# A change to a kernel

A Trainium2 kernel in raw Bass. Each change is traced through the code before it is run; then its result is given, and at the end why.

## The inputs

The reference program's inputs, by name, type and shape:

~~~text
x: float32 [4, 256, 256]
ctx_2048: float32 [4, 64, 256]
g_xattn: float32 [1]
g_ffn: float32 [1]
L0_xattn_ln_w: float32 [256]
L0_xattn_ln_b: float32 [256]
L0_xattn_wq: float32 [2048, 256]
L0_xattn_wq_scale: float32 []
L0_xattn_q_in_scale: float32 [256]
L0_xattn_wqx: float32 [2048, 256]
L0_xattn_wqx_scale: float32 []
L0_xattn_qx_in_scale: float32 [256]
L0_xattn_wk: float32 [1024, 256]
L0_xattn_wk_scale: float32 []
L0_xattn_k_in_scale: float32 [256]
L0_xattn_wv: float32 [1024, 256]
L0_xattn_wv_scale: float32 []
L0_xattn_v_in_scale: float32 [256]
L0_xattn_w_kv_x: float32 [2048, 256]
L0_xattn_qln_w: float32 [128]
L0_xattn_qln_b: float32 [128]
L0_xattn_kln_w: float32 [128]
L0_xattn_kln_b: float32 [128]
L0_xattn_qxln_w: float32 [128]
L0_xattn_qxln_b: float32 [128]
L0_xattn_kxln_w: float32 [128]
L0_xattn_kxln_b: float32 [128]
L0_xattn_wproj: float32 [256, 4096]
L0_xattn_proj_w_scale: float32 []
L0_xattn_proj_in_scale: float32 []
L0_xattn_proj_smooth: float32 [4096]
L0_ffn_w_router: float32 [256, 8]
L0_ffn_w1: float32 [8, 256, 176]
L0_ffn_w2: float32 [8, 176, 256]
L0_ffn_w3: float32 [8, 256, 176]
L0_ffn_ws1: float32 [256, 352]
L0_ffn_ws2: float32 [352, 256]
L0_ffn_ws3: float32 [256, 352]
~~~

## The kernel

This version passes the check below. Parts that the changes do not touch are left out, as marked.

~~~python
from contextlib import ExitStack
import concourse.bass as bass
from concourse import mybir
F32 = mybir.dt.float32
F16 = mybir.dt.float16
BF16 = mybir.dt.bfloat16
U16 = mybir.dt.uint16
ALU = mybir.AluOpType
ACT = mybir.ActivationFunctionType
AX = mybir.AxisListType.X
P = 128
B, S, H = 4, 256, 256
SC = 64
D = 128
G = 8
NT = B * S // P
C = H // P
ITEMS = B * G
EPS = 1e-5
LNB = 5
GW = (LNB + 1) * D
RING = 4
SLOT = 4 * H
NW = 16
NP = 8
MAGIC = 1.5 * 2.0 ** 30
TOP = 448.0 / 256.0
NUDGE = 1.0 + 2.0 ** -12
E, F, FS = 8, 176, 352
FT = (E * F + FS + P - 1) // P
FTAIL = E * F + FS - (FT - 1) * P
UW = 3 * H
EARLY = RING - 1
# ... lines 34 to 37 left out
def build(nc, x, ctxT, wall, wp, vecs, scal, wr, ffn, t1, t3, t2, consts, sel, out):
    with ExitStack() as ctx:
        def sb(name, shape, dt):
            return ctx.enter_context(nc.sbuf_tensor(name, shape, dt))
        def sem(name):
            return ctx.enter_context(nc.semaphore(name))
        x_sb = sb("x_sb", [P, NT * H], F32)
        cst = sb("cst", [P, 2 * P + E], F32)
        ident, centre, rev = cst[:, 0:P], cst[:, P:2 * P], cst[:, 2 * P:2 * P + E]
# ... lines 47 to 52 left out
        phi = sb("phi", [P, G * 4 * H], F16)
        plo = sb("plo", [P, G * 4 * H], BF16)
        ring = sb("ring", [P, RING, SLOT], F32)
        xq = sb("xq", [P, 4, C, B * S], F16)
        kxhi = sb("kxhi", [P, B, G, SC], F16)
        kxlo = sb("kxlo", [P, B, G, SC], BF16)
        vxhi = sb("vxhi", [SC, B * G * D], F16)
        vxlo = sb("vxlo", [SC, B * G * D], BF16)
        wr_sb = sb("wr_sb", [P, C * E], F32)
        wrhi = sb("wrhi", [P, C * E], F16)
        wrlo = sb("wrlo", [P, C * E], BF16)
        stage = sb("stage", [P, 2048], F32)
        xn = sb("xn", [P, 2, 2 * LNB * D], F32)
        q32 = sb("q32", [P, LNB * S], F32)
        flat_sq = sb("sq", [P, 2 * LNB * D], F32)
# ... lines 68 to 76 left out
        inv8 = sb("inv8", [P, 8], F32)
        sm8 = sb("sm8", [P, 4 * G], F32)
        aff = sb("aff", [P, 8], F32)
        tmp8 = sb("tmp8", [P, 4 * G], F32)
        var = sb("var", [P, 2 * LNB], F32)
        rstd = sb("rstd", [P, 2 * LNB], F32)
        negmax = sb("negmax", [P, 8], F32)
        rsum = sb("rsum", [P, 8], F32)
        rinv = sb("rinv", [P, 8], F32)
# ... lines 86 to 100 stand in the diff
            return late[:, at[0] - cols:at[0]]
        prob = cut(1024)
        pT = cut(1024)
        probx = cut(256)
        qk = cut(LNB * S // 2).bitcast(F16)
        yq = cut(512).bitcast(BF16)
# ... lines 107 to 112 stand in the diff
        vuse = sb("vuse", [P, 2, 2, D], F32)
        mhi = xq[:, 0, :, :]
        mlo = xq[:, 1, :, :].bitcast(BF16)
        silu = xq[:, 2, 0, :].bitcast(F32), xq[:, 2, 1, :].bitcast(F32)
        hmid = xq[:, 3, 0, :].bitcast(F32), xq[:, 3, 1, :].bitcast(F32)
        hfull = prob[:, 0:512], prob[:, 512:1024]
        hhi = [pT[:, 256 * u:256 * u + 256].bitcast(F16) for u in range(2)]
        hlo = [pT[:, 512 + 256 * u:768 + 256 * u].bitcast(BF16) for u in range(2)]
        combT = q32[0:2 * E + 1, 640:1152].bitcast(F16)
        r_s, r_a, r_o1, r_o2, r_s2 = (q32[:, NT * E * n:NT * E * (n + 1)].rearrange("p (n e) -> p n e", n=NT) for n in range(5))
        r_m = q32[:, 320:352].rearrange("p (m n) -> p m n", m=4)
        comb = q32[:, 352:352 + NT * (E + 1)].bitcast(F16).rearrange("p (n e) -> p n e", n=NT)
        ps = ctx.enter_context(nc.psum_tensor("ps", [P, 8, 512], F32))
# ... lines 126 to 132 stand in the diff
            exp_done xexp_done sq_done vraw_done aff_done pT_done pxThi_done y_done
            max_done xmax_done red_done var_done xn_done qhi_done khi_done pxTlo_done yx_done clip_done round_done catq_done acc_done rinv_done
            pow_done pn_done pxn_done qlo_done klo_done vuse_done
            f_zero f_hi f_lo f_bn f_ve f_rs f_x1 f_T f_hiT f_loT f_rt f_sig f_r f_combT_ps f_combT
            f_h1 f_h3 f_cb f_silu f_t f_h f_hhi f_hlo f_down f_out""".split()
        s = {n: sem(n) for n in names}
        ld_raw = [sem(f"ld_raw{n}") for n in range(RING)]
# ... lines 140 to 146 stand in the diff
            v = w[:, :].rearrange("p (c g n) -> p c g n", c=C, g=G)
            if k < 2:
                return v[:, c, 2 * m:2 * m + 2, 256 * k:256 * k + 256]
            return v[:, c, 4 * m:4 * m + 4, 512 + 128 * (k - 2):640 + 128 * (k - 2)]
# ... lines 151 to 163 left out
        def _(sp):
            sp.dma_start(x_sb[:, :].rearrange("p (n d) -> p n d", n=NT), x.rearrange("(n p) d -> p n d", p=P)).then_inc(s["ld_x"], 16)
            sp.dma_start(vec[:, :], vecs).then_inc(s["ld_small"], 16)
            sp.dma_start(sca[:, :], scal.to_broadcast([P, 8])).then_inc(s["ld_small"], 16)
            sp.dma_start(cst[:, :], consts).then_inc(s["ld_small"], 16)
            for n in range(NW + NP):
                if n >= RING:
                    m = n - RING
                    if m < NW:
                        sp.wait_ge(s["wps"], 2 * m + 2)
                    else:
                        sp.wait_ge(s["raw_used_hi"], m - NW + 1)
# ... lines 176 to 191 stand in the diff
                    sp.wait_ge(s["raw_used_lo"], NP - RING + q + 1)
                else:
                    sp.wait_ge(s["f_hi"], q - RING + 1)
                    sp.wait_ge(s["f_lo"], q - RING + 1)
                slot = ring[:, q % RING, 0:UW]
                if j < FT - 1:
                    sp.dma_start(slot, ffn[:, j * UW:(j + 1) * UW]).then_inc(s["ffn_in"], 16)
                else:
                    sp.dma_start(slot[:, 0:H].rearrange("p (c f) -> p c f", c=C)[:, :, 0:FTAIL], t1.rearrange("(c p) f -> p c f", p=P)).then_inc(s["ffn_in"], 16)
                    sp.dma_start(slot[:, H:2 * H].rearrange("p (c f) -> p c f", c=C)[:, :, 0:FTAIL], t3.rearrange("(c p) f -> p c f", p=P)).then_inc(s["ffn_in"], 16)
                    sp.dma_start(slot[0:FTAIL, 2 * H:3 * H], t2).then_inc(s["ffn_in"], 16)
                sp.wait_ge(s["ffn_in"], loaded(j))
            for h in range(2):
                sp.wait_ge(s["f_out"], 2 * h + 2)
                sp.dma_start(out.rearrange("(n p) d -> p n d", p=P)[:, 4 * h:4 * h + 4, :],
                             x_sb[:, :].rearrange("p (n d) -> p n d", n=NT)[:, 4 * h:4 * h + 4, :]).then_inc(s["st_out"], 16)
            sp.wait_ge(s["st_out"], 32)
        @block.tensor
        def _(pe):
            def mm(o, lhsT, rhs, start, stop, **k):
                return nc.tensor.matmul(o, lhsT, rhs, start=start, stop=stop, **k)
            def split3(o, ahi, alo, bhi, blo, start, stop):
                mm(o, ahi, bhi, start, False)
                mm(o, ahi, blo, False, False)
# ... lines 216 to 263 stand in the diff
                        last = mm(o, lhsT, wlo[:, bass.ds(gc + (c * G * GW + col), w)], False, c == C - 1)
                if t == 1:
                    last.then_inc(s["qkv_ps"], 1)
            def transpose_heads(par, first, heads, tile_step):
                for h in range(heads):
                    for t in range(2):
                        blk = first + h + t * tile_step
                        last = nc.tensor.transpose(bank(7, P, h * S + t * P), xn[:, par, blk * D:(blk + 1) * D], ident)
                last.then_inc(s["T_ps"], 1)
            def transpose_q(i, par):
                wait(pe, "xn_done", i + 1)
# ... lines 275 to 279 left out
            def transpose_key(i, par):
                wait(pe, "aff_done", 3 * i + 2)
                transpose_heads(par, 8, 1, 1)
# ... lines 283 to 336 left out
            def item(i, par, first=False, project_next=True, transpose_next=True):
# ... lines 338 to 351 left out
                prob_transposes(i)
                wait(pe, "pxn_done", i + 1)
                if transpose_next:
                    transpose_key(i + 1, 1 - par)
# ... lines 356 to 373 stand in the diff
                item(2 * j, 0)
                item(2 * j + 1, 1)
            item(ITEMS - 2, 0, project_next=False)
            item(ITEMS - 1, 1, project_next=False, transpose_next=False)
            cross_values(ITEMS - 1)
            def input_transposes(h, banks):
                pe.wait_ge(s["f_x1"], 4 * h + 4)
                for c in range(C):
# ... lines 382 to 404 left out
            def spread(h, j, par):
                tok = slice(512 * h, 512 * h + 512)
                mm(bank(4 + par), sel_sb[:, bass.ds(j * P, P)], combT[:, tok], True, True).then_inc(s["f_cb"], 1)
# ... lines 408 to 453 left out
        def _(act):
            def copy(o, i, **k):
                return nc.scalar.activation(o, i, ACT.Identity, **k)
            act.wait_ge(s["ld_small"], 48)
            nc.scalar.activation(gate[:, :], sca[:, 6:8], ACT.Tanh).then_inc(s["gates_ready"], 1)
            act.wait_ge(s["vecs_ready"], 1)
# ... lines 460 to 505 stand in the diff
                    if n == 2:
                        wait(act, "klo_done", i)
                    else:
                        wait(act, "qlo_done", 2 * i + n - 1)
                    wait(act, "T_ps", 3 * i + n + 1)
                    copy(q32[:, at_:at_ + cols], bank(7, cols), scale=aff[:, 2 * n:2 * n + 1], bias=aff[:, 2 * n + 1:2 * n + 2]).then_inc(s["aff_done"], 1)
            def softmax(i):
                wait(act, "max_done", i + 1)
                wait(act, "pT_ps", 2 * i)
                for n in range(4):
                    last = nc.scalar.activation(prob[:, n * S:(n + 1) * S], bank(3 + n // 2, S, (n % 2) * S), ACT.Exp,
                                                bias=negmax[:, n:n + 1], accum_out=rsum[:, n:n + 1])
                last.then_inc(s["exp_done"], 1)
            def cross_softmax(i):
                wait(act, "xmax_done", i + 1)
                wait(act, "pxT_ps", i)
                for n in range(4):
                    last = nc.scalar.activation(probx[:, n * SC:(n + 1) * SC], bank(5, SC, n * SC), ACT.Exp,
                                                bias=negmax[:, 4 + n:5 + n], accum_out=rsum[:, 4 + n:5 + n])
                last.then_inc(s["xexp_done"], 1)
            def prob_out(i):
                wait(act, "O_ps", i)
                for tc in range(2):
                    wait(act, "pT_ps", 2 * i + tc + 1)
                    copy(pT[:, tc * 512:(tc + 1) * 512], bank(3 + tc)).then_inc(s["pT_done"], 1)
            def cross_prob_out(i):
                wait(act, "Ox_ps", i)
                wait(act, "pxT_ps", i + 1)
                copy(pxThi[:, :], bank(5, 512, 0, SC)).then_inc(s["pxThi_done"], 1)
            def quantise_in(i):
                wait(act, "O_ps", i + 1)
                wait(act, "round_done", 2 * i - 1)
                col = held(act, (i % G) * 4)
# ... lines 539 to 561 left out
            def weight_heads(j):
                wait(act, "ffn_in", loaded(j))
                if isinstance(j, int) and j == FT - 1:
                    act.wait_ge(s["f_zero"], 2)
                    src, dst = ring_slot(EARLY), whi[:, j * UW:(j + 1) * UW]
                    copy(dst[:, 0:2 * H].rearrange("p (n f) -> p n f", n=4)[:, :, 0:FTAIL], src[:, 0:2 * H].rearrange("p (n f) -> p n f", n=4)[:, :, 0:FTAIL])
                    copy(dst[0:FTAIL, 2 * H:], src[0:FTAIL, 2 * H:]).then_inc(s["f_hi"], 1)
                else:
                    q = j if isinstance(j, int) and j < EARLY else j + 1
                    copy(whi[:, bass.ds(j * UW, UW)], ring_slot(q)).then_inc(s["f_hi"], 1)
            def proj_split(n):
                act.wait_ge(ld_raw[n % RING], 16 * ((NW + n) // RING + 1))
# ... lines 574 to 587 stand in the diff
            item(ITEMS - 2, 0, project_next=False)
            item(ITEMS - 1, 1, project_next=False, transpose_next=False)
            def input_heads(h, banks):
                for c in range(C):
                    act.wait_ge(s["f_T"], 2 * h + c + 1)
                    copy(mhi[:, c, 512 * h:512 * h + 512], bank(banks[c])).then_inc(s["f_hiT"], 1)
# ... lines 594 to 596 left out
            nc.scalar.activation(r_s[:, :, :].rearrange("p n e -> p (n e)"), bank(5, NT * E), ACT.Sigmoid).then_inc(s["f_sig"], 1)
            def hidden(k, par, tile=None):
# ... lines 599 to 605 left out
                copy(hhi[par], hfull[par]).then_inc(s["f_hhi"], 1)
# ... lines 607 to 617 left out
        def _(dve):
            V = nc.vector
            def layer_stats(src, bn_name, ve_name, base, first=0, end=NT):
                for n in range(first, end):
                    V.bn_stats(bn[:, n, :], src[:, n * H:(n + 1) * H]).then_inc(s[bn_name], 1)
                for n in range(first, end):
                    dve.wait_ge(s[bn_name], base + n - first + 1)
                    last = V.bn_aggr(mv[:, n, :], bn[:, n, :])
                last.then_inc(s[bn_name], 1)
                dve.wait_ge(s[bn_name], base + end - first + 1)
                V.tensor_scalar(ve[:, first:end], mv[:, first:end, 1], EPS, None, ALU.add).then_inc(s[ve_name], 1)
            V.memset(mhalf[:, :], -0.5).then_inc(s["mhalf_set"], 1)
            dve.wait_ge(s["ld_x"], 16)
            layer_stats(x_sb, "bn_done", "ve_done", 0)
            dve.wait_ge(s["ld_small"], 48)
            V.tensor_copy(ident16[:, :], ident).then_inc(s["consts16"], 1)
# ... lines 634 to 636 left out
            V.tensor_copy(aff[:, 4:8], vec[:, V_AFF + 4:V_AFF + 8]).then_inc(s["vecs_ready"], 1)
            V.tensor_scalar(tmp8[:, 0:8], vec[:, V_IN:V_IN + 8], 256.0, None, ALU.mult).then_inc(s["consts16"], 1)
            dve.wait_ge(s["consts16"], 2)
            V.reciprocal(inv8[:, :], tmp8[:, 0:8]).then_inc(s["consts16"], 1)
            dve.wait_ge(s["consts16"], 3)
            V.tensor_scalar(tmp8[:, :], vec[:, V_SMOOTH:V_SMOOTH + 4 * G], 256.0, None, ALU.mult).then_inc(s["consts16"], 1)
            dve.wait_ge(s["consts16"], 4)
            V.reciprocal(sm8[:, :], tmp8[:, :]).then_inc(s["consts16"], 1)
            dve.wait_ge(s["gates_ready"], 1)
# ... lines 646 to 652 stand in the diff
                src = x1 if r else x_sb
# ... lines 654 to 706 stand in the diff
                    last = V.tensor_copy(kxhi[:, 2 * m + r, :, :], src[:, r])
                last.then_inc(s["kx_hi"], 1)
                dve.wait_ge(s["kx_hi"], m + 1)
# ... lines 710 to 729 stand in the diff
                wait(dve, ("scores", "xscores")[n], i)
                cols = slice(512 * n, 512 * n + 512)
                V.tensor_copy(qk[:, cols], q32[:, cols]).then_inc(s["qhi_done"], 1)
            def key_heads_and_tails(i):
                wait(dve, "aff_done", 3 * i + 3)
                V.tensor_copy(qk[:, 1024:1280], q32[:, 1024:1280]).then_inc(s["khi_done"], 1)
                wait(dve, "khi_done", i + 1)
                V.tensor_tensor(qklo[:, 1024:1280], q32[:, 1024:1280], qk[:, 1024:1280], ALU.subtract).then_inc(s["klo_done"], 1)
            def maxima(i):
                wait(dve, "scores", i + 1)
                V.tensor_reduce(negmax[:, 0:4], ps[:, 3:5, :].rearrange("p a (t s) -> p (a t) s", t=2), AX, ALU.max, negate=True).then_inc(s["max_done"], 1)
            def cross_maxima(i):
                wait(dve, "xscores", i + 1)
                V.tensor_reduce(negmax[:, 4:8], bank(5, 4 * SC).rearrange("p (a s) -> p a s", a=4), AX, ALU.max, negate=True).then_inc(s["xmax_done"], 1)
# ... lines 744 to 750 left out
            def cross_tail(i):
                wait(dve, "pxThi_done", i + 1)
                V.tensor_tensor(pxTlo[:, :], bank(5, 512, 0, SC), pxThi[:, :], ALU.subtract).then_inc(s["pxTlo_done"], 1)
            def accumulate(i):
# ... lines 755 to 757 left out
                V.scalar_tensor_tensor(v, bank(6), pscale[:, 0:1], v, ALU.mult, ALU.add).then_inc(s["acc_done"], 1)
            def cross_out(i):
# ... lines 760 to 762 left out
                V.tensor_tensor(yq[:, 512:1024].rearrange("p (h n) -> p h n", h=2), bank(7).rearrange("p (h n) -> p h n", h=2), inv, ALU.mult).then_inc(s["yx_done"], 1)
# ... lines 764 to 772 left out
            def item(i, par, first=False, project_next=True, transpose_next=True):
# ... lines 774 to 798 left out
                elif transpose_next:
                    dve.wait_ge(s["acc_done"], (B - 1) * G)
# ... lines 801 to 804 left out
            def moe_input(first, end):
                for n in range(first, end):
                    V.tensor_scalar(stage[:, n * H:(n + 1) * H], x_sb[:, n * H:(n + 1) * H], mv[:, n, 0:1], rs8[:, n:n + 1],
                                    ALU.subtract, ALU.mult).then_inc(s["f_x1"], 1)
            def weight_tails(j):
                wait(dve, "f_hi", split_count(j))
                if isinstance(j, int) and j == FT - 1:
                    src, hi, lo = ring_slot(EARLY), whi[:, j * UW:(j + 1) * UW], wlo[:, j * UW:(j + 1) * UW]
                    a, b_, c_ = (v[:, 0:2 * H].rearrange("p (n f) -> p n f", n=4)[:, :, 0:FTAIL] for v in (lo, src, hi))
                    V.tensor_tensor(a, b_, c_, ALU.subtract)
                    V.tensor_tensor(lo[0:FTAIL, 2 * H:], src[0:FTAIL, 2 * H:], hi[0:FTAIL, 2 * H:], ALU.subtract).then_inc(s["f_lo"], 1)
# ... lines 816 to 837 stand in the diff
            item(ITEMS - 2, 0, project_next=False)
            item(ITEMS - 1, 1, project_next=False, transpose_next=False)
            cross_out(ITEMS - 1)
            round_out(ITEMS - 1)
            def input_tails(h, banks):
                for c in range(C):
                    dve.wait_ge(s["f_hiT"], 2 * h + c + 1)
                    cols = slice(512 * h, 512 * h + 512)
                    V.tensor_tensor(mlo[:, c, cols], bank(banks[c]), mhi[:, c, cols], ALU.subtract).then_inc(s["f_loT"], 1)
# ... lines 847 to 882 left out
            def hidden(k, par, tile=None):
# ... lines 884 to 888 left out
                V.tensor_tensor(hfull[par], bank(4 + par), hmid[par], ALU.mult).then_inc(s["f_h"], 1)
# ... lines 890 to 892 left out
                V.tensor_tensor(hlo[par], hfull[par], hhi[par], ALU.subtract).then_inc(s["f_hlo"], 1)
            for h in range(2):
# ... lines 895 to 904 left out
                for r in range(2):
                    v = x_sb[:, (2 * h + r) * 512:(2 * h + r + 1) * 512]
                    V.scalar_tensor_tensor(v, bank(6 + r), gate[:, 1:2], v, ALU.mult, ALU.add).then_inc(s["f_out"], 1)
        @block.gpsimd
        def _(pool):
            PL = nc.gpsimd
            pool.wait_ge(s["mhalf_set"], 1)
            for r in range(2):
                pool.wait_ge(s["ve_done"], r + 1)
                if r:
                    pool.wait_ge(s["x1_done"], NT)
                PL.tensor_tensor(rs8[:, :], ve[:, :], mhalf[:, 0:NT], ALU.pow).then_inc(s["rs_done"], 1)
            for m in range(2):
                pool.wait_ge(s["ve_done"], 3 + m)
                if m:
                    pool.wait_ge(s["kx_xn"], m)
# ... lines 921 to 926 stand in the diff
            def query_tails(i, n):
                wait(pool, "qhi_done", 2 * i + n + 1)
                cols = slice(512 * n, 512 * n + 512)
                PL.tensor_tensor(qklo[:, cols], q32[:, cols], qk[:, cols], ALU.subtract).then_inc(s["qlo_done"], 1)
            def copy_v(i, par):
                PL.tensor_scalar(vuse[:, par, :, :], vraw[:, par, :, :], 1.0, 1.0, ALU.mult, ALU.mult).then_inc(s["vuse_done"], 1)
# ... lines 933 to 938 left out
            def normalise_cross_probs(i):
                wait(pool, "rinv_done", 2 * i + 2)
                px = probx.rearrange("p (n t) -> p n t", n=4)
                PL.tensor_tensor(px, px, rinv[:, 4:8].unsqueeze(2).to_broadcast([P, 4, SC]), ALU.mult).then_inc(s["pxn_done"], 1)
            def item(i, par, project_next=True, transpose_next=True):
                normalise_probs(i)
                if transpose_next:
                    wait(pool, "vraw_done", i + 2)
# ... lines 947 to 949 left out
                if project_next:
                    power(i + 2)
                if transpose_next:
# ... lines 953 to 963 stand in the diff
                item(2 * j, 0)
                item(2 * j + 1, 1)
            item(ITEMS - 2, 0, project_next=False)
            pool.wait_ge(s["qkv_ps"], ITEMS)
            for w in (whi, wlo):
                PL.memset(w[:, (FT - 1) * UW:FT * UW], 0.0).then_inc(s["f_zero"], 1)
            pool.wait_ge(s["f_ve"], 1)
            PL.tensor_tensor(rs8[:, 0:MID], ve[:, 0:MID], mhalf[:, 0:MID], ALU.pow).then_inc(s["f_rs"], 1)
            item(ITEMS - 1, 1, project_next=False, transpose_next=False)
            pool.wait_ge(s["f_ve"], 2)
            PL.tensor_tensor(rs8[:, MID:NT], ve[:, MID:NT], mhalf[:, MID:NT], ALU.pow).then_inc(s["f_rs"], 1)
_SCALARS = ['L0_xattn_wq_scale', 'L0_xattn_wqx_scale', 'L0_xattn_wk_scale', 'L0_xattn_wv_scale',
            'L0_xattn_proj_w_scale', 'L0_xattn_proj_in_scale', 'g_xattn', 'g_ffn']
def kernel(**inputs):
    import numpy as _np
    import concourse.bacc as _bacc
# ... lines 980 to 986 stand in the diff
    vecs = _np.concatenate(
        [cols(a[f"xattn_{k}_in_scale"], C) for k in ("q", "qx", "k", "v")] + [cols(a["xattn_ln_w"], C), cols(a["xattn_ln_b"], C)]
        + [cols(a[f"xattn_{k}ln_{p}"], 1) for k in ("q", "qx", "k", "kx") for p in "wb"] + [smooth], axis=1)
    scal = _np.concatenate([a[k.replace("L0_", "")].reshape(1, 1) for k in _SCALARS], axis=1)
    w1, w3 = (_np.concatenate([a[f"ffn_{e}"].transpose(1, 0, 2).reshape(H, E * F), a[f"ffn_{sh}"]], axis=1) for e, sh in (("w1", "ws1"), ("w3", "ws3")))
    w2 = _np.concatenate([a["ffn_w2"].reshape(E * F, H), a["ffn_ws2"]])
# ... lines 993 to 1009 left out
~~~

## The check

Each version is built for the chip and then run in the instruction-level simulator with its race detector on. The run must end, and the outputs must be finite and agree with the reference within bounds. A version can fail by a data race, a semaphore race, a deadlock, NaN or inf, wrong values, a read of memory that it has not written, or a refusal by the build. The simulator fills memory that was never written with NaN and refuses most reads of bytes that still belong to an earlier tile. The race detector takes semaphore waits and drains, with what follows from them, as order. Queue order serves between TensorE's matmuls and transposes, except in the row-tile case below; on another engine it does not order a compute instruction's write after an earlier compute instruction's read, whatever the distance. It also counts as data races, when nothing orders them, two engines on one PSUM bank and 32-partition quadrant, reads included; two matmuls from different row tiles of one tiling mode into one bank and quadrant; and two Pool instructions in which different Q7 cores both read or both write the same 16 partitions, the cores being counted from each operand's start partition. A wait on an engine's compute instruction covers its earlier compute instructions. Most reads of SBUF or PSUM bytes last written under another tensor's name are refused, padding included.

## Change 1, to the kernel above

~~~diff
--- before.py
+++ after.py
@@ -86,15 +86,13 @@
         kvhi = late[:, 0:2048].bitcast(F16).rearrange("p (c n) -> p c n", c=C)
         kvlo = late[:, 2048:4096].bitcast(BF16).rearrange("p (c n) -> p c n", c=C)
         cT = q32[:, 0:512].rearrange("p (c n) -> p c n", c=C)
-        chi = q32[:, 512:768].bitcast(F16).rearrange("p (c n) -> p c n", c=C)
-        clo = q32[:, 768:1024].bitcast(BF16).rearrange("p (c n) -> p c n", c=C)
-        vshi = stage[:, 0:1024].bitcast(F16).rearrange("p (m n) -> p m n", m=2)
-        vslo = stage[:, 1024:2048].bitcast(BF16).rearrange("p (m n) -> p m n", m=2)
+        vshi = phi[:, 0:2048].rearrange("p (m n) -> p m n", m=2)
+        vslo = plo[:, 0:2048].rearrange("p (m n) -> p m n", m=2)
+        kxn = xq[:, 0:2, :, :].rearrange("p a c n -> p (a c n)").bitcast(F32)
         lnT = stage[:, :].rearrange("p (c n) -> p c n", c=C)
         x1 = xn[:, :, :].rearrange("p a b -> p (a b)")[:, 0:NT * H]
-        flat_xn = xn[:, :, :].rearrange("p a b -> p (a b)")
-        y1 = flat_sq[:, 0:512].bitcast(BF16)
-        h1 = flat_sq[:, 512:1024].bitcast(F16)
+        y1 = [flat_sq[:, 512 * u:512 * u + 512].bitcast(BF16) for u in range(2)]
+        h1 = [x1[:, 512 * u:512 * u + 512].bitcast(F16) for u in range(2)]
         at = [0]
         def cut(cols):
             at[0] += cols
@@ -107,6 +105,7 @@
         hq = cut(512).bitcast(F16)
         qklo = sb("qklo", [P, LNB * S], BF16)
         catq = sb("catq", [P, 4, S], F16)
+        chi, clo = catq[:, 0:C, :], catq[:, C:2 * C, :].bitcast(BF16)
         pxThi = sb("pxThi", [SC, 2 * S], F16)
         pxTlo = sb("pxTlo", [SC, 2 * S], BF16)
         vraw = sb("vraw", [P, 2, 2, D], F32)
@@ -126,7 +125,7 @@
         def bank(n, cols=512, first=0, rows=P):
             return ps[0:rows, n, first:first + cols]
         names = """ld_x ld_small ld_ctx ld_vx st_out ffn_in
-            consts16 mhalf_set vecs_ready gates_ready bn_done ve_done rs_done x1_done lnT_ps lnT_sb quant
+            consts16 mhalf_set y1_done vecs_ready gates_ready bn_done ve_done rs_done x1_done lnT_ps lnT_sb quant
             wps whi_done wlo_done raw_used_hi raw_used_lo ctx_hi ctx_lo kv_ps kx_sq kx_var kx_pow kx_xn vx_hi vx_lo
             kxT_ps kx_aff kx_hi kx_lo
             scores xscores qkv_ps T_ps pT_ps pxT_ps O_ps Ox_ps proj_ps
@@ -140,7 +139,8 @@
         def wait(eng, name, v):
             if not isinstance(v, int) or v > 0:
                 eng.wait_ge(s[name] if isinstance(name, str) else name, v)
-        KINDS = [0] * 4 + [1] * 4 + [2] * 2 + [3] * 2 + [4] * 2 + [5] * 2
+        KINDS = [4] * 2 + [5] * 2 + [0] * 4 + [1] * 4 + [2] * 2 + [3] * 2
+        W_BANK = [m if m < 8 else m % 4 for m in range(2 * NW)]
         def w_dest(w, n, c):
             k = KINDS[n]
             m = n - KINDS.index(k)
@@ -176,16 +176,17 @@
                         sp.wait_ge(s["raw_used_lo"], m - NW + 1)
                 src = wall[:, n * SLOT:(n + 1) * SLOT] if n < NW else wp[:, (n - NW) * SLOT:(n - NW + 1) * SLOT]
                 sp.dma_start(ring[:, n % RING, :], src).then_inc(ld_raw[n % RING], 16)
+                if n == 13:
+                    sp.wait_ge(s["vx_hi"], 2)
+                    sp.wait_ge(s["vx_lo"], 2)
+                    for b in range(B):
+                        rows = slice(SC * (b % 2), SC * (b % 2) + SC)
+                        sp.dma_start(vxhi[:, b * G * D:(b + 1) * G * D], vshi[rows, b // 2, :]).then_inc(s["ld_vx"], 16)
+                        sp.dma_start(vxlo[:, b * G * D:(b + 1) * G * D], vslo[rows, b // 2, :]).then_inc(s["ld_vx"], 16)
                 if n == 3:
                     sp.dma_start(cT, ctxT.rearrange("(c p) t -> p c t", p=P)).then_inc(s["ld_ctx"], 16)
                     sp.dma_start(wr_sb[:, :].rearrange("p (c e) -> p c e", c=C), wr.rearrange("(c p) e -> p c e", p=P)).then_inc(s["ld_ctx"], 16)
                     sp.dma_start(sel_sb[:, :], sel).then_inc(s["ld_ctx"], 16)
-            sp.wait_ge(s["vx_hi"], 2)
-            sp.wait_ge(s["vx_lo"], 2)
-            for b in range(B):
-                rows = slice(SC * (b % 2), SC * (b % 2) + SC)
-                sp.dma_start(vxhi[:, b * G * D:(b + 1) * G * D], vshi[rows, b // 2, :]).then_inc(s["ld_vx"], 16)
-                sp.dma_start(vxlo[:, b * G * D:(b + 1) * G * D], vslo[rows, b // 2, :]).then_inc(s["ld_vx"], 16)
             for q, j in enumerate(ORDER):
                 if q < RING:
                     sp.wait_ge(s["raw_used_hi"], NP - RING + q + 1)
@@ -216,48 +217,64 @@
                 return mm(o, alo, bhi, False, stop)
             def ln_transposes():
                 pe.wait_ge(s["x1_done"], 2 * NT)
+                pe.wait_ge(s["kx_aff"], 2)
+                pe.wait_ge(s["vx_lo"], 2)
                 for c in range(C):
                     for n in range(NT):
                         last = nc.tensor.transpose(bank(4 + 2 * c + n // 4, P, (n % 4) * P), x1[:, n * H + c * P:n * H + (c + 1) * P], ident)
                         if n % 4 == 3:
                             last.then_inc(s["lnT_ps"], 1)
-            pe.wait_ge(s["ld_small"], 48)
-            for n in range(NW):
+            def weight_product(n):
                 pe.wait_ge(ld_raw[n % RING], 16 * (n // RING + 1))
                 right = ident if KINDS[n] in (3, 5) else centre
                 for c in range(C):
                     m = 2 * n + c
-                    if m >= 4:
-                        pe.wait_ge(s["wlo_done"], m - 3)
+                    if m >= 8:
+                        users = [u for u in range(m) if W_BANK[u] == W_BANK[m]]
+                        pe.wait_ge(s["wlo_done"], users[-1] + 1)
                     for k in range(4):
-                        last = mm(bank(m % 4, P, k * P), ring[:, n % RING, k * H + c * P:k * H + (c + 1) * P], right, True, True)
+                        last = mm(bank(W_BANK[m], P, k * P), ring[:, n % RING, k * H + c * P:k * H + (c + 1) * P], right, True, True)
                     last.then_inc(s["wps"], 1)
-                if n == 7:
-                    ln_transposes()
-            pe.wait_ge(s["ctx_hi"], 1)
-            pe.wait_ge(s["ctx_lo"], 1)
-            pe.wait_ge(s["whi_done"], 2 * NW)
-            pe.wait_ge(s["wlo_done"], 2 * NW)
-            pe.wait_ge(s["lnT_sb"], 4)
-            for m in range(2):
-                for n in range(4):
+            def context_products(m):
+                if m == 0:
+                    pe.wait_ge(s["ctx_hi"], 1)
+                    pe.wait_ge(s["ctx_lo"], 1)
+                    pe.wait_ge(s["wlo_done"], 8)
+                else:
+                    pe.wait_ge(s["vx_lo"], m)
+                for n in (2, 3, 0, 1):
+                    if n == 0:
+                        wait(pe, "kx_aff", m)
                     for c in range(C):
-                        last = split3(bank(4 * m + n), chi[:, c, m * P:(m + 1) * P], clo[:, c, m * P:(m + 1) * P],
+                        last = split3(bank(4 + n), chi[:, c, m * P:(m + 1) * P], clo[:, c, m * P:(m + 1) * P],
                                       kvhi[:, c, n * 512:(n + 1) * 512], kvlo[:, c, n * 512:(n + 1) * 512], c == 0, c == C - 1)
                 last.then_inc(s["kv_ps"], 1)
-            for m in range(2):
+            def context_transposes(m):
                 pe.wait_ge(s["kx_xn"], m + 1)
                 for g in range(G):
-                    last = nc.tensor.transpose(bank(4 * m + g // 4, P, (g % 4) * P), flat_xn[:, m * 1024 + g * P:m * 1024 + (g + 1) * P], ident)
+                    last = nc.tensor.transpose(bank(4 + g // 4, P, (g % 4) * P), kxn[:, m * 1024 + g * P:m * 1024 + (g + 1) * P], ident)
                 last.then_inc(s["kxT_ps"], 1)
-            def project(i, t):
-                if t == 0:
+            pe.wait_ge(s["ld_small"], 48)
+            for n in range(NW):
+                weight_product(n)
+                if n == 5:
+                    context_products(0)
+                if n == 6:
+                    context_transposes(0)
+                if n == 7:
+                    context_products(1)
+                if n == 9:
+                    context_transposes(1)
+                if n == 10:
+                    ln_transposes()
+            def project(i, t, base=0):
+                if t == 0 and base == 0:
                     wait(pe, "xn_done", i)
                     wait(pe, "vraw_done", i)
                 tok = held(pe, (i // G) * S + t * P)
                 gc = held(pe, (i % G) * GW)
                 for kind, col, w in ((0, 0, 256), (2, 512, 128), (1, 256, 256), (3, 640, 128)):
-                    o = bank(t, w, col) if col < 512 else bank(2, w, 256 * t + col - 512)
+                    o = bank(base + t, w, col) if col < 512 else bank(base + 2, w, 256 * t + col - 512)
                     for c in range(C):
                         lhsT = xq[:, kind, c, bass.ds(tok, P)]
                         mm(o, lhsT, whi[:, bass.ds(gc + (c * G * GW + col), w)], c == 0, False)
@@ -356,18 +373,17 @@
                 cross_prob_transposes()
                 values(i, par)
             pe.wait_ge(s["quant"], 8)
-            pe.wait_ge(s["kx_xn"], 2)
-            pe.wait_ge(s["vx_lo"], 2)
-            pe.wait_ge(s["kx_aff"], 2)
+            pe.wait_ge(s["wlo_done"], 2 * NW)
             project(0, 0)
             project(0, 1)
+            project(1, 0, 3)
+            project(1, 1, 3)
             transpose_q(0, 0)
             transpose_qx(0, 0)
             transpose_key(0, 0)
-            project(1, 0)
-            project(1, 1)
-            pe.wait_ge(s["kx_lo"], 2)
             pe.wait_ge(s["ld_vx"], 16 * 2 * B)
+            pe.wait_ge(s["xn_done"], 2)
+            pe.wait_ge(s["vraw_done"], 2)
             item(0, 0, first=True)
             item(1, 1)
             with pe.Fori(1, ITEMS // 2 - 1) as j:
@@ -460,46 +476,53 @@
             def w_evacuate(n):
                 for c in range(C):
                     act.wait_ge(s["wps"], 2 * n + c + 1)
-                    src = bank((2 * n + c) % 4)
+                    src = bank(W_BANK[2 * n + c])
                     k = KINDS[n]
                     if k < 4:
                         o = w_dest(whi, n, c)
                         src = src.rearrange("p (g w) -> p g w", g=o.shape[1])
                         last = copy(o, src, scale=wscale[:, 2 * k + c:2 * k + c + 1])
                     else:
-                        last = copy(kvhi[:, c, (n - 12) * 512:(n - 11) * 512], src)
+                        last = copy(kvhi[:, c, n * 512:(n + 1) * 512], src)
                     last.then_inc(s["whi_done"], 1)
+            def context_squares(m):
+                act.wait_ge(s["kv_ps"], m + 1)
+                wait(act, "kx_var", m)
+                nc.scalar.activation(flat_sq[:, 0:1024], ps[:, 4:6, :].rearrange("p a b -> p (a b)"), ACT.Square, scale=D ** -0.5).then_inc(s["kx_sq"], 1)
+                copy(vshi[:, m, :], ps[:, 6:8, :].rearrange("p a b -> p (a b)")).then_inc(s["vx_hi"], 1)
+            def context_affine(m):
+                act.wait_ge(s["kxT_ps"], m + 1)
+                wait(act, "kx_lo", m)
+                copy(q32[:, 0:1024], ps[:, 4:6, :].rearrange("p a b -> p (a b)"), scale=aff[:, 6:7], bias=aff[:, 7:8]).then_inc(s["kx_aff"], 1)
             for n in range(NW):
                 w_evacuate(n)
+                if n == 1:
+                    act.wait_ge(s["ld_ctx"], 48)
+                    copy(chi, cT).then_inc(s["ctx_hi"], 1)
+                    copy(wrhi[:, :], wr_sb[:, :]).then_inc(s["ctx_hi"], 1)
+                if n == 5:
+                    context_squares(0)
+                if n == 6:
+                    context_affine(0)
                 if n == 7:
+                    context_squares(1)
+                if n == 9:
+                    context_affine(1)
+                if n == 10:
                     for c in range(C):
                         for h in range(2):
                             act.wait_ge(s["lnT_ps"], 2 * c + h + 1)
                             copy(lnT[:, c, 512 * h:512 * h + 512], bank(4 + 2 * c + h), scale=vec[:, V_LNW + c:V_LNW + c + 1],
                                  bias=vec[:, V_LNB + c:V_LNB + c + 1]).then_inc(s["lnT_sb"], 1)
-                if n == 8:
-                    act.wait_ge(s["ld_ctx"], 48)
-                    copy(chi, cT).then_inc(s["ctx_hi"], 1)
-                    copy(wrhi[:, :], wr_sb[:, :]).then_inc(s["ctx_hi"], 1)
-            act.wait_ge(s["quant"], 8)
-            for m in range(2):
-                act.wait_ge(s["kv_ps"], m + 1)
-                wait(act, "kx_var", m)
-                nc.scalar.activation(flat_sq[:, 0:1024], ps[:, 4 * m:4 * m + 2, :].rearrange("p a b -> p (a b)"), ACT.Square, scale=D ** -0.5).then_inc(s["kx_sq"], 1)
-                copy(vshi[:, m, :], ps[:, 4 * m + 2:4 * m + 4, :].rearrange("p a b -> p (a b)")).then_inc(s["vx_hi"], 1)
-            for m in range(2):
-                act.wait_ge(s["kxT_ps"], m + 1)
-                wait(act, "kx_lo", m)
-                copy(q32[:, 0:1024], ps[:, 4 * m:4 * m + 2, :].rearrange("p a b -> p (a b)"), scale=aff[:, 6:7], bias=aff[:, 7:8]).then_inc(s["kx_aff"], 1)
-            def squares(i):
+            def squares(i, base=0):
                 wait(act, "qkv_ps", i + 1)
-                nc.scalar.activation(flat_sq[:, 0:8 * D], ps[:, 0:2, :].rearrange("p a b -> p (a b)"), ACT.Square, scale=D ** -0.5)
+                nc.scalar.activation(flat_sq[:, 0:8 * D], ps[:, base:base + 2, :].rearrange("p a b -> p (a b)"), ACT.Square, scale=D ** -0.5)
                 nc.scalar.activation(flat_sq[:, 8 * D:10 * D].rearrange("p (t d) -> p t d", t=2),
-                                     bank(2).rearrange("p (t d) -> p t d", t=2)[:, :, 0:D], ACT.Square, scale=D ** -0.5).then_inc(s["sq_done"], 1)
-            def copy_v(i, par):
+                                     bank(base + 2).rearrange("p (t d) -> p t d", t=2)[:, :, 0:D], ACT.Square, scale=D ** -0.5).then_inc(s["sq_done"], 1)
+            def copy_v(i, par, base=0):
                 wait(act, "qkv_ps", i + 1)
                 wait(act, "vuse_done", i - 1)
-                copy(vraw[:, par, :, :], bank(2).rearrange("p (t d) -> p t d", t=2)[:, :, D:2 * D]).then_inc(s["vraw_done"], 1)
+                copy(vraw[:, par, :, :], bank(base + 2).rearrange("p (t d) -> p t d", t=2)[:, :, D:2 * D]).then_inc(s["vraw_done"], 1)
             def affine(i, parts):
                 for n in parts:
                     cols, at_ = ((512, 0), (512, 512), (256, 1024))[n]
@@ -574,14 +597,22 @@
                 copy(phi[:, n * SLOT:(n + 1) * SLOT], ring[:, n % RING, :]).then_inc(s["raw_used_hi"], 1)
             squares(0)
             copy_v(0, 0)
-            act.wait_ge(s["kx_lo"], 2)
-            affine(0, (0, 1, 2))
-            squares(1)
-            copy_v(1, 1)
-            for n in range(NP):
-                proj_split(n)
+            act.wait_ge(s["ld_vx"], 16 * 2 * B)
+            proj_split(0)
+            act.wait_ge(s["red_done"], 1)
+            squares(1, 3)
+            copy_v(1, 1, 3)
+            proj_split(1)
+            affine(0, (0,))
+            proj_split(2)
+            affine(0, (1, 2))
+            proj_split(3)
             item(0, 0)
+            proj_split(4)
+            proj_split(5)
             item(1, 1)
+            proj_split(6)
+            proj_split(7)
             with act.Fori(1, ITEMS // 2 - 1) as j:
                 item(2 * j, 0)
                 item(2 * j + 1, 1)
@@ -646,7 +677,7 @@
             V.tensor_scalar(pscale[:, :], sca[:, 4:5], sca[:, 5:6], 256.0, ALU.mult, ALU.mult).then_inc(s["consts16"], 1)
             dve.wait_ge(s["consts16"], 6)
             V.tensor_scalar(pscale[:, :], pscale[:, :], gate[:, 0:1], None, ALU.mult).then_inc(s["consts16"], 1)
-            for r in range(2):
+            def normalise_tokens(r):
                 dve.wait_ge(s["rs_done"], r + 1)
                 if r:
                     dve.wait_ge(s["x1_done"], NT)
@@ -654,53 +685,41 @@
                 for n in range(NT):
                     V.tensor_scalar(x1[:, n * H:(n + 1) * H], src[:, n * H:(n + 1) * H], mv[:, n, 0:1], rs8[:, n:n + 1],
                                     ALU.subtract, ALU.mult).then_inc(s["x1_done"], 1)
-                if r == 0:
-                    dve.wait_ge(s["x1_done"], NT)
-                    layer_stats(x1, "bn_done", "ve_done", NT + 1)
             def w_tail(n):
                 for c in range(C):
                     dve.wait_ge(s["whi_done"], 2 * n + c + 1)
-                    src = bank((2 * n + c) % 4)
+                    src = bank(W_BANK[2 * n + c])
                     k = KINDS[n]
                     if k < 4:
                         o, hi = w_dest(wlo, n, c), w_dest(whi, n, c)
                         src = src.rearrange("p (g w) -> p g w", g=o.shape[1])
                         last = V.scalar_tensor_tensor(o, src, wscale[:, 2 * k + c:2 * k + c + 1], hi, ALU.mult, ALU.subtract)
                     else:
-                        cols = slice((n - 12) * 512, (n - 11) * 512)
+                        cols = slice(n * 512, (n + 1) * 512)
                         last = V.tensor_tensor(kvlo[:, c, cols], src, kvhi[:, c, cols], ALU.subtract)
                     last.then_inc(s["wlo_done"], 1)
-            def quantise(k, c):
-                done = 4 * c + k
-                wait(dve, "quant", done)
-                V.tensor_scalar(y1, lnT[:, c, :], inv8[:, 2 * k + c:2 * k + c + 1], -TOP, ALU.mult, ALU.max).then_inc(s["clip_done"], 1)
-                dve.wait_ge(s["clip_done"], 2 * done + 1)
-                V.tensor_scalar(h1, y1, NUDGE, TOP, ALU.mult, ALU.min).then_inc(s["clip_done"], 1)
-                dve.wait_ge(s["clip_done"], 2 * done + 2)
-                V.tensor_scalar(xq[:, k, c, :].bitcast(U16), h1.bitcast(U16), MAGIC, MAGIC, ALU.add, ALU.subtract).then_inc(s["quant"], 1)
-            for n in range(NW):
-                w_tail(n)
-                if n == 7:
-                    for c in range(C):
-                        dve.wait_ge(s["lnT_sb"], 2 * c + 2)
-                        for k in range(4):
-                            quantise(k, c)
-                if n == 8:
-                    dve.wait_ge(s["ctx_hi"], 2)
-                    V.tensor_tensor(clo, cT, chi, ALU.subtract).then_inc(s["ctx_lo"], 1)
-                    V.tensor_tensor(wrlo[:, :], wr_sb[:, :], wrhi[:, :], ALU.subtract).then_inc(s["ctx_lo"], 1)
-            for m in range(2):
+            def quantise(q):
+                parts = [(q + u, (q + u) % 4, (q + u) // 4) for u in range(2)]
+                wait(dve, "quant", q)
+                for n, k, c in parts:
+                    dve.wait_ge(s["y1_done"], n + 1)
+                    V.tensor_scalar(h1[n % 2], y1[n % 2], NUDGE, TOP, ALU.mult, ALU.min).then_inc(s["clip_done"], 1)
+                for n, k, c in parts:
+                    dve.wait_ge(s["clip_done"], n + 1)
+                    V.tensor_scalar(xq[:, k, c, :].bitcast(U16), h1[n % 2].bitcast(U16), MAGIC, MAGIC, ALU.add, ALU.subtract).then_inc(s["quant"], 1)
+            def context_sums(m):
                 dve.wait_ge(s["kx_sq"], m + 1)
                 V.tensor_reduce(ve[:, :], flat_sq[:, 0:1024].rearrange("p (g d) -> p g d", g=G), AX, ALU.add).then_inc(s["kx_var"], 1)
                 dve.wait_ge(s["kx_var"], m + 1)
                 V.tensor_scalar(bn[:, :, 0], ve[:, :], EPS, None, ALU.add).then_inc(s["ve_done"], 1)
                 dve.wait_ge(s["vx_hi"], m + 1)
-                V.tensor_tensor(vslo[:, m, :], ps[:, 4 * m + 2:4 * m + 4, :].rearrange("p a b -> p (a b)"), vshi[:, m, :], ALU.subtract).then_inc(s["vx_lo"], 1)
+                V.tensor_tensor(vslo[:, m, :], ps[:, 6:8, :].rearrange("p a b -> p (a b)"), vshi[:, m, :], ALU.subtract).then_inc(s["vx_lo"], 1)
+            def context_normalise(m):
                 dve.wait_ge(s["kx_pow"], m + 1)
-                V.tensor_tensor(flat_xn[:, m * 1024:(m + 1) * 1024].rearrange("p (g d) -> p g d", g=G),
-                                ps[:, 4 * m:4 * m + 2, :].rearrange("p a (g d) -> p (a g) d", d=D),
+                V.tensor_tensor(kxn[:, m * 1024:(m + 1) * 1024].rearrange("p (g d) -> p g d", g=G),
+                                ps[:, 4:6, :].rearrange("p a (g d) -> p (a g) d", d=D),
                                 rs8[:, :].unsqueeze(2).to_broadcast([P, G, D]), ALU.mult).then_inc(s["kx_xn"], 1)
-            for m in range(2):
+            def context_split(m):
                 dve.wait_ge(s["kx_aff"], m + 1)
                 src = q32[:, 0:1024].rearrange("p (g b t) -> p b g t", g=G, b=2)
                 for r in range(2):
@@ -710,20 +729,48 @@
                 for r in range(2):
                     last = V.tensor_tensor(kxlo[:, 2 * m + r, :, :], src[:, r], kxhi[:, 2 * m + r, :, :], ALU.subtract)
                 last.then_inc(s["kx_lo"], 1)
+            normalise_tokens(0)
+            for n in range(NW):
+                w_tail(n)
+                if n == 0:
+                    dve.wait_ge(s["x1_done"], NT)
+                    layer_stats(x1, "bn_done", "ve_done", NT + 1)
+                if n == 1:
+                    dve.wait_ge(s["ctx_hi"], 2)
+                    V.tensor_tensor(clo, cT, chi, ALU.subtract).then_inc(s["ctx_lo"], 1)
+                    V.tensor_tensor(wrlo[:, :], wr_sb[:, :], wrhi[:, :], ALU.subtract).then_inc(s["ctx_lo"], 1)
+                    normalise_tokens(1)
+                if n == 5:
+                    context_sums(0)
+                if n == 6:
+                    context_normalise(0)
+                if n == 7:
+                    context_split(0)
+                if n == 8:
+                    context_sums(1)
+                if n == 9:
+                    context_normalise(1)
+                if n == 10:
+                    context_split(1)
+                if n == 11:
+                    dve.wait_ge(s["kxT_ps"], 2)
+                    dve.wait_ge(s["lnT_ps"], 4)
+                if 12 <= n < NW:
+                    quantise(2 * (n - 12))
             def sums(i):
                 wait(dve, "sq_done", i + 1)
                 V.tensor_reduce(var[:, :], flat_sq[:, :].rearrange("p (g d) -> p g d", d=D), AX, ALU.add).then_inc(s["red_done"], 1)
             def add_eps(i):
                 wait(dve, "red_done", i + 1)
                 V.tensor_scalar(var[:, :], var[:, :], EPS, None, ALU.add).then_inc(s["var_done"], 1)
-            def normalise(i, par):
+            def normalise(i, par, base=0):
                 wait(dve, "pow_done", i + 1)
                 wait(dve, "vraw_done", i + 1)
                 V.tensor_tensor(xn[:, par, 0:8 * D].rearrange("p (g d) -> p g d", d=D),
-                                ps[:, 0:2, :].rearrange("p a (g d) -> p (a g) d", d=D),
+                                ps[:, base:base + 2, :].rearrange("p a (g d) -> p (a g) d", d=D),
                                 rstd[:, 0:8].unsqueeze(2).to_broadcast([P, 8, D]), ALU.mult)
                 V.tensor_tensor(xn[:, par, 8 * D:10 * D].rearrange("p (g d) -> p g d", d=D),
-                                bank(2).rearrange("p (g d) -> p g d", g=2)[:, :, 0:D],
+                                bank(base + 2).rearrange("p (g d) -> p g d", g=2)[:, :, 0:D],
                                 rstd[:, 8:10].unsqueeze(2).to_broadcast([P, 2, D]), ALU.mult).then_inc(s["xn_done"], 1)
             def query_heads(i, n):
                 wait(dve, "aff_done", 3 * i + n + 1)
@@ -816,22 +863,31 @@
                 else:
                     q = j if isinstance(j, int) and j < EARLY else j + 1
                     V.tensor_tensor(wlo[:, bass.ds(j * UW, UW)], ring_slot(q), whi[:, bass.ds(j * UW, UW)], ALU.subtract).then_inc(s["f_lo"], 1)
-            dve.wait_ge(s["kxT_ps"], 2)
-            sums(0)
-            add_eps(0)
-            normalise(0, 0)
-            query_heads(0, 0)
-            query_heads(0, 1)
-            key_heads_and_tails(0)
-            sums(1)
-            add_eps(1)
-            normalise(1, 1)
-            for n in range(NP):
+            def proj_tail(n):
                 dve.wait_ge(s["raw_used_hi"], n + 1)
                 cols = slice(n * SLOT, (n + 1) * SLOT)
                 V.tensor_tensor(plo[:, cols], ring[:, n % RING, :], phi[:, cols], ALU.subtract).then_inc(s["raw_used_lo"], 1)
+            dve.wait_ge(s["ld_vx"], 16 * 2 * B)
+            sums(0)
+            add_eps(0)
+            proj_tail(0)
+            normalise(0, 0)
+            sums(1)
+            dve.wait_ge(s["pow_done"], 1)
+            add_eps(1)
+            proj_tail(1)
+            query_heads(0, 0)
+            proj_tail(2)
+            normalise(1, 1, 3)
+            query_heads(0, 1)
+            key_heads_and_tails(0)
+            proj_tail(3)
             item(0, 0, first=True)
+            proj_tail(4)
+            proj_tail(5)
             item(1, 1)
+            proj_tail(6)
+            proj_tail(7)
             with dve.Fori(1, ITEMS // 2 - 1) as j:
                 item(2 * j, 0)
                 item(2 * j + 1, 1)
@@ -921,6 +977,13 @@
                 else:
                     pool.wait_ge(s["x1_done"], 2 * NT)
                 PL.tensor_tensor(rs8[:, :], bn[:, :, 0], mhalf[:, 0:NT], ALU.pow).then_inc(s["kx_pow"], 1)
+            for n in range(4 * C):
+                k, c = n % 4, n // 4
+                pool.wait_ge(s["lnT_sb"], 2 * c + 2)
+                pool.wait_ge(s["kx_var"], 2)
+                if n >= 2:
+                    pool.wait_ge(s["clip_done"], n - 1)
+                PL.tensor_scalar(y1[n % 2], lnT[:, c, :], inv8[:, 2 * k + c:2 * k + c + 1], -TOP, ALU.mult, ALU.max).then_inc(s["y1_done"], 1)
             def power(i):
                 wait(pool, "var_done", i + 1)
                 PL.tensor_tensor(rstd[:, :], var[:, :], mhalf[:, :], ALU.pow).then_inc(s["pow_done"], 1)
@@ -953,11 +1016,12 @@
                     copy_v(i + 1, 1 - par)
                     query_tails(i + 1, 1)
             power(0)
+            pool.wait_ge(s["xn_done"], 1)
+            power(1)
             wait(pool, "vraw_done", 1)
             query_tails(0, 0)
             copy_v(0, 0)
             query_tails(0, 1)
-            power(1)
             item(0, 0)
             item(1, 1)
             with pool.Fori(1, ITEMS // 2 - 1) as j:
@@ -980,7 +1044,7 @@
     from concourse.bass_utils import run_bass_kernel_spmd as _run
     a = {k.replace("L0_", ""): _np.asarray(v) for k, v in inputs.items()}
     cols = lambda v, n: v.reshape(n, P).T
-    wall = _np.concatenate([a["xattn_wq"], a["xattn_wqx"], a["xattn_wk"], a["xattn_wv"], a["xattn_w_kv_x"]])
+    wall = _np.concatenate([a["xattn_w_kv_x"], a["xattn_wq"], a["xattn_wqx"], a["xattn_wk"], a["xattn_wv"]])
     wall = wall.reshape(64, P, H).transpose(1, 0, 2).reshape(P, 64 * H)
     wp = a["xattn_wproj"].T.reshape(2, G, 2, P, H).transpose(3, 1, 0, 2, 4).reshape(P, G * 4 * H)
     smooth = a["xattn_proj_smooth"].reshape(2, G, 2, P).transpose(3, 1, 0, 2).reshape(P, 4 * G)
~~~

### Trace

1. The hunks in order.
 - Views: `vshi/vslo` move to `phi/plo[:, 0:2048]`; new `kxn` over `xq[:, 0:2]`; two halves each for `y1` (in `flat_sq`) and `h1` (in `x1`); `chi/clo` move into `catq`.
 - Names and order: new `y1_done`; `KINDS` and `wall` put the context weights first; new `W_BANK`.
 - SP: the `ld_vx` DMAs go after load 13.
 - PE: context products and transposes on banks 4-7 are interleaved with the weight products; item 1 is projected into banks 3-5.
 - ACT and DVE: matching interleaving, `base` arguments, projection splits spread around items 0 and 1.
 - Pool: makes `y1`; `power(1)` comes earlier.

2. Weight banks. `W_BANK` gives m=0..7 banks 0..7, then m%4. m=8 waits wlo_done 1; m=12 has users [0, 8] and waits 9; m=31 has last user 27 and waits 28. DVE reads each bank after `whi_done`, so the ACT read precedes it. Slots 0..3 are now kinds 4,4,5,5, and `kvhi[:, c, n*512...]` with n=0..3 matches `w_kv_x` first in `wall`.

3. Is the first context product safe on banks 4-7? It follows product 5 and waits `wlo_done` 8, which covers m=0..7: all of kvhi/kvlo and banks 4-7. ctx_hi 1 and ctx_lo 1 cover chi/clo. Each is [P,2,256] in `catq` [P,4,256], written under that name. For m=1, banks 6,7 wait vx_lo 1 and banks 4,5 wait `kx_aff` 1, the last reader of the transposes.

4. Transposes. kx_xn 1 follows the DVE read of banks 4,5, and kx_sq put the ACT read before that. `ln_transposes` waits kx_aff 2 and vx_lo 2, freeing banks 4-7. `kxn` is 4096 F16 = 2048 F32 columns, apart from `x1`, so `x1` stays intact for the layer-norm transposes.

5. Can the interleaving deadlock? PE after product 6 needs kx_xn 1: DVE n=6 needs wps 14 (issued), then kx_pow 1, which needs ve_done 3 and x1_done 16, given at n=5 and n=1. PE after 7 needs vx_lo 1 and kx_aff 1, from DVE n=5 and ACT n=6. DVE n=8 needs kx_sq 2 from ACT n=7 and wps 18; product 8 waits wlo_done 13 and 14, from w_tail(6). PE after 9 needs kx_xn 2, from DVE n=9 with wps 20 met. After 10 it needs kx_aff 2 from ACT n=9, whose kx_lo 1 comes from DVE n=7. SP after load 13 needs vx_lo 2, from DVE n=8, whose inputs are slots already loaded. No cycle.

6. Scratch reuse. `rs8` for m=0 waits x1_done 2*NT; for m=1, kx_xn 1. `bn[:, :, 0]` is rewritten at n=8 after DVE waited kx_pow 1. `ve` is rewritten after rs_done 2, then after kx_pow 1, which implies ve_done 3. `context_affine(0)` overwrites cT in q32: kxT_ps 1 follows kx_xn 1, later than both reads of cT.

7. Quantising. Pool writes y1[0], y1[1], then for n=2 waits clip_done 1, the read of y1[0]; for n=7, clip_done 6. Its first write waits `kx_var` 2, past the last reduction of flat_sq, and that also covers `inv8`, made earlier on DVE. DVE q=0 waits y1_done 1 and 2, writes both h1 halves and waits clip_done 1 and 2. At q=2 quant 2 covers the earlier h1 reads. h1 overlays x1, and `lnT_ps` 4 at n=11 closes that; `kxT_ps` 2 closes xq over kxn. q=0,2,4,6 gives quant 8. All operands are SBUF, as Pool needs.

8. Does the smaller clip_done total (8, was 16) starve a later wait? No printed item line waits on it. `wait(act, "round_done", 2 * i - 1)` fits round_done counting both rounding steps. The item's rounding lines are left out, so no fault can be rested there.

9. Projection of two items. PE waits quant 8 and wlo_done 32; banks 4,5 are free because quant 8 follows Pool's lnT_sb waits. Item 0 uses banks 0,1,2, item 1 banks 3,4,5. Before `item(0)`, xn_done 2 and vraw_done 2 release 3-5; squares(1) is behind xn_done 2 through sq, red, var and pow. Removed `kx_xn`, `vx_lo`, `kx_aff` and `kx_lo` waits: quant 8 is a later DVE instruction than those that give `kx_xn`, `vx_lo` and `kx_lo`, and comes after DVE's own wait for `kx_aff` 2 in context_split(1).

10. var, rstd, flat_sq. normalise(0) waits pow_done 1, so sums(1) may overwrite var. Pool waits xn_done 1 before power(1) rewrites rstd. ACT waits red_done 1 before squares(1, 3). squares(2) waits qkv_ps 3, which PE gives after xn_done 2. ACT lost its kx_lo 2 wait before affine(0) overwrites q32; red_done 1 stands after context_split(1) on DVE and closes it.

11. phi and plo. ACT and DVE both wait ld_vx 128 before slot 0, so the DMA reads of vshi/vslo are done. Handshake: split(0), squares(1), split(1), affine 0, split(2), affines 1 and 2, split(3) on ACT; tail(0), normalise(0), sums(1), tail(1), query 0, tail(2), normalise(1), query 1, key, tail(3) on DVE. Each wait points at something earlier on the other side. Load 20 needs raw_used_hi and raw_used_lo 1, from slot 0. Item i uses slot i%8; slots 0-3 are ready before item 0, 4-5 before item 1, 6-7 before item 2, ahead of the DVE work their projections need. The exact PE waits there are left out.

12. Weighing: nothing certain or possible was found open. The riskiest new access is ACT's overwrite of phi slots 0 and 1, which hold vshi, closed by `act.wait_ge(s["ld_vx"], 16 * 2 * B)`. The residual risk is in unseen item lines. The forecast is a pass.

Verdict before the run: it passes the check (chance of passing: 82 in 100).

### Result

The version passed the check.

## Why change 1 passed

A near version failed with a data race:

~~~text
RaceCondition: Single-core race (core 0)
WRITE(xn) without proper synchronization with prior op READ(xn) which is DVE instruction #111, but this WRITE is only synchronized with DVE instructions through #110.
Prior Instruction I-3043 : DVE TensorScalarPtr wait:S[clip_done]>=1 out=[dt.uint16@xq_set:[[8192, 128], [1, 1024]]] in=[dt.uint16@xn_set:[[5120, 128], [1, 1024]], 1610612736, 1610612736] op0=AluOpType.add reverse0=False op1=AluOpType.subtract reverse1=False apply_transpose=False is_tensor_scalar_addr=False is_scalar_tensor_tensor=False is_tensor_tensor_scan=False negate_second_output=False  update:S[quant]++1
[cut]
~~~

From that version to this one:

~~~diff
--- before.py
+++ after.py
@@ -380,6 +380,6 @@
             project(1, 1, 3)
             transpose_q(0, 0)
+            transpose_qx(0, 0)
             transpose_key(0, 0)
-            transpose_qx(0, 0)
             pe.wait_ge(s["ld_vx"], 16 * 2 * B)
             pe.wait_ge(s["xn_done"], 2)
@@ -606,5 +606,5 @@
             affine(0, (0,))
             proj_split(2)
-            affine(0, (2, 1))
+            affine(0, (1, 2))
             proj_split(3)
             item(0, 0)
@@ -701,4 +701,5 @@
             def quantise(q):
                 parts = [(q + u, (q + u) % 4, (q + u) // 4) for u in range(2)]
+                wait(dve, "quant", q)
                 for n, k, c in parts:
                     dve.wait_ge(s["y1_done"], n + 1)
@@ -879,6 +880,6 @@
             proj_tail(2)
             normalise(1, 1, 3)
+            query_heads(0, 1)
             key_heads_and_tails(0)
-            query_heads(0, 1)
             proj_tail(3)
             item(0, 0, first=True)
~~~

The tightest place is the reuse of the two `h1` halves, which lie in `x1` and so in `xn`. `quantise(q)` writes `h1[0]` and `h1[1]`, then reads each into `xq` and increments `quant`. The next call rewrites both. `wait(dve, "quant", q)` closes this: at q = 2 it requires `quant` 2, given by both reads.

The near version lacks that line. Its prior instruction reads 1024 two-byte elements of `xn`, writes `xq`, waits `clip_done` >= 1 and increments `quant`: the read of `h1[0]` for n = 0. The message does not print the write; it is likely the one to `h1[0]` for n = 2. What remained were the `clip_done` waits, and `y1_done` 3 through Pool's wait on `clip_done` 1. These cover the clips, not the rounding read, which fits DVE #110 covered and #111 not.

The deciding rule is the check's own: outside TensorE, queue order does not order a compute instruction's write after an earlier compute instruction's read, and the message confirms it. The near version's other differences, the order of `transpose_qx`, `affine(0, (2, 1))` and `query_heads(0, 1)`, do not touch the reported pair; their effect alone is not run. The other bank, scratch and DMA reuses that the trace follows up to `item(0)` stand behind printed waits; the waits inside the items are partly left out.

The trace in hindsight. The forecast was right. Step 7 decided it with "At q=2 quant 2 covers the earlier h1 reads", the very order that the near version loses. Recounted: m = 31 shares its bank last with 27 and waits 28; product 8 waits 13 and 14; `ld_vx` reaches 16 * 2 * 4 = 128; `clip_done` ends at 8. Step 8 rested on left-out rounding lines, and step 11 on left-out PE waits and the slot use of the items; the pass settles both doubts for the simulator, not for the chip.

To carry over. When a split or paired scratch buffer is rewritten by the same VectorE that last read it, look for a wait on the semaphore of that last read or of a later VectorE compute instruction, a wait on another engine's instruction that stands behind such a wait, or an explicit drain; a wait on the producing step's semaphore stops short of the read.
